# A change to a kernel

A Trainium2 kernel in raw Bass. Each change is traced through the code before it is run; then its result is given, and at the end why.

## The inputs

From the reference program:

~~~python
kernel_name = 'mk_conv_attn_hybrid_d4_conv_nhwc256_r2_5c16b1'
~~~

The reference program's inputs, by name, type and shape:

~~~text
x: float32 [1, 32, 32, 128]
L0_conv_qkv_w: float32 [384, 128]
L0_conv_qkv_b: float32 [384]
L0_conv_proj_w: float32 [128, 128]
L0_conv_proj_b: float32 [128]
L0_conv_rpb: float32 [8, 13, 13]
L1_conv_wq_proj: float32 [128, 128]
L1_conv_bq_proj: float32 [128]
L1_conv_wk_proj: float32 [128, 128]
L1_conv_bk_proj: float32 [128]
L1_conv_wv_proj: float32 [128, 128]
L1_conv_bv_proj: float32 [128]
L1_conv_wq_a: float32 [128, 128]
L1_conv_bq_a: float32 [128]
L1_conv_wk_a: float32 [128, 128]
L1_conv_bk_a: float32 [128]
L1_conv_wv_a: float32 [128, 128]
L1_conv_bv_a: float32 [128]
L1_conv_wo_a: float32 [128, 128]
L1_conv_bo_a: float32 [128]
L1_conv_conv_w: float32 [5, 5, 128, 128]
L1_conv_conv_b: float32 [128]
L1_conv_ln1_g: float32 [128]
L1_conv_ln1_b: float32 [128]
L1_conv_ln2_g: float32 [128]
L1_conv_ln2_b: float32 [128]
L2_attn_Wqkv: float32 [128, 384]
L2_attn_Wproj: float32 [128, 128]
L2_attn_bproj: float32 [128]
L2_ffn_Wr: float32 [128, 8]
L2_ffn_br: float32 [8]
L2_ffn_ln_g: float32 [8, 128]
L2_ffn_ln_b: float32 [8, 128]
L2_ffn_W1: float32 [8, 128, 512]
L2_ffn_b1: float32 [8, 512]
L2_ffn_W2: float32 [8, 512, 128]
L2_ffn_b2: float32 [8, 128]
L3_attn_W_q: float32 [128, 64]
L3_attn_W_k: float32 [128, 64]
L3_attn_W_v: float32 [128, 64]
L3_attn_W_o: float32 [64, 128]
L3_attn_b_o: float32 [128]
L3_ffn_gate_w: float32 [128, 8]
L3_ffn_gate_b: float32 [8]
L3_ffn_w1: float32 [8, 128, 512]
L3_ffn_b1: float32 [8, 512]
L3_ffn_w2: float32 [8, 512, 128]
L3_ffn_b2: float32 [8, 128]
~~~

## The kernel

This version passes the check below. Parts that the changes do not touch are left out, as marked.

~~~python
from contextlib import ExitStack
import concourse.bass as bass
from concourse import mybir
P = 128
IMG = 32
T = IMG * IMG // P
# ... lines 7 to 12 stand in the diff
ACT = mybir.ActivationFunctionType
AX = mybir.AxisListType
NEG = -1.0e30
FMAX = 3.4028234e38
NH8, HD8 = 8, 16
NH4, HD4 = 4, 32
KW = 7
REL = 2 * KW - 1
ROWS = P // IMG
LR = 3 * ROWS
KV = 4
# ... lines 24 to 29 stand in the diff
E = 8
FH = 512
# ... lines 32 to 39 stand in the diff
NVEC = sum(c for _, c in VEC.values())
ROWVEC = ["L0_conv_v_b", "L1_conv_bv_a", "L1_conv_bo_a", "L1_conv_ln1_g", "L1_conv_ln1_b", "L1_conv_ln2_g",
          "L1_conv_ln2_b", "L2_attn_bproj", "L3_attn_b_o"]
NROW = len(ROWVEC) * P + 2 * E
# ... lines 44 to 58 stand in the diff
    "norm_gain": [("ln1_norm_gain", T), ("ln2_norm_gain", T)],
# ... lines 60 to 65 stand in the diff
    "row_maxima": [("n0_nmx", T), ("n1_nmx", HEADS // 2), ("n2_nmx", T), ("n3_nmx", T)],
    "probabilities": [("n0_p", HEADS), ("n1_p", HEADS), ("n2_p", T * NH4), ("n3_p", T)],
# ... lines 68 to 74 stand in the diff
    "projected_ps": [("n0_proj", T), ("n1_proj", T), ("n2_proj", T), ("n3_proj", T)],
    "residual_added": [("n0_add", T), ("n1_add", T), ("n2_add", T), ("n3_add", T)],
}
for _kind, _count in (("lg_ps", 1), ("lg", 1), ("ex", 1), ("cmp", 2 * T), ("cwt_ps", 2), ("cwT", 2), ("b2_ps", 2), ("b2", 2),
# ... lines 79 to 88 left out
def build(nc, A, out):
    with ExitStack() as ctx:
        def sb(name, shape, dt=F32):
            return ctx.enter_context(nc.sbuf_tensor(name, shape, dt))
        sems = {}
        def S(name):
            name = PLACE.get(name, (name, 0))[0]
            if name not in sems:
                sems[name] = ctx.enter_context(nc.semaphore(name))
            return sems[name]
        def at(name, k):
            return S(name), PLACE.get(name, (name, 0))[1] + k
        ps = ctx.enter_context(nc.psum_tensor("ps", [P, 8, HALF], F32))
        ident = sb("ident", [P, P])
        ones = sb("ones", [P, P])
# ... lines 104 to 110 stand in the diff
        first = sb("first", [P, 4 * P + NVEC])
        w0 = first[:, 0:4 * P].rearrange("p (a c) -> p a c", a=4)
# ... lines 113 to 115 left out
        w1 = sb("w1", [P, 7, P])
# ... lines 117 to 120 left out
        w3q = late[:, 4 * P:4 * P + 3 * U].rearrange("p (a u) -> p a u", a=3)
        rout = late[:, 4 * P + 3 * U:].rearrange("p (a e) -> p a e", a=2)
        w3o = sb("w3o", [U, P])
        fw1 = sb("fw1", [P, E, FH])
# ... lines 125 to 138 stand in the diff
        cwT = tabs[0:E, 4 * N:5 * N]
        kvpad = tabs[:, 5 * N:5 * N + (IMG + 4) ** 2].rearrange("p (r w) -> p r w", r=IMG + 4)
        xT = sb("xT", [P, N])
# ... lines 142 to 158 stand in the diff
        rs = sb("rs", [P, 2, 8])
        st = sb("st", [P, T, 6])
# ... lines 161 to 163 left out
        gv = sb("gv", [P, 1])
        grs = sb("grs", [P, 1])
        ve = sb("ve", [P, T])
        rstd = sb("rstd", [P, T])
        loc = sb("loc", [P, 2, T])
        sloc = sb("sloc", [T, 8])
        top8 = sb("top8", [T, 8])
        topi = sb("topi", [T, 8], U32)
# ... lines 172 to 179 stand in the diff
        rsm = sb("rsm", [P, T])
# ... lines 181 to 184 left out
        def row(name):
            k = ROWVEC.index(name) * P
            return rows[:, k:k + P]
        def col(name, i=0):
            k = VEC[name][0] + i
            return vcols[:, k:k + 1]
        def halves(t):
            return t[:, 0:HALF], t[:, HALF:N]
        def n0_lo(t):
            return max(t - 1, 0)
        def n0_hi(t):
            return min(t + 2, T)
# ... lines 197 to 204 left out
        def copied(eng, name, m, every):
            if by_act(m, every):
                eng.wait_ge(*at(f"{name}_pta", (m + 1) // every))
            else:
                eng.wait_ge(*at(f"{name}_ptd", m + 1 - (m + 1) // every))
        block = ctx.enter_context(nc.Block())
        @block.sync
        def _(sp):
            sp.dma_start(xT[:, :], A["xT"]).then_inc(S("x_in"), 16)
            sp.dma_start(first[:, :], A["first"]).then_inc(S("first_in"), 16)
            sp.wait_ge(*at("rpb_zero", 1))
            sp.dma_start(rpbT[0:REL, :, :], A["rpbT"]).then_inc(S("rpb_in"), 16)
            sp.dma_start(rows[:, :], A["rows"].partition_broadcast(P)).then_inc(S("row_in"), 16)
            sp.dma_start(w1[:, :, :], A["w1"]).then_inc(S("w1_in"), 16)
            sp.dma_start(convw[:, :, :], A["convw"]).then_inc(S("conv_in"), 16)
# ... lines 220 to 227 stand in the diff
                sp.wait_ge(*at("m2_fc2", 2 * (e + 1)))
                sp.dma_start(fw2[:, e, :, :], A["m3_w2"][:, e]).then_inc(S("fv_in"), 16)
            for t in range(T):
                sp.wait_ge(*at("y_ready", t + 1))
                sp.dma_start(out_v[:, t, :], aK[:, t, :]).then_inc(S("y_out"), 16)
            sp.wait_ge(*at("y_out", 16 * T))
        @block.gpsimd
        def _(pool):
            link = Chain(pool, S("pool_chain"))
            def select(ap, pattern, base, mult, op=ALU.is_ge, fill=0.0):
                return pool.affine_select(out=ap, in_=ap, pattern=pattern, base=base, channel_multiplier=mult,
                                          compare_op=op, fill=fill)
# ... lines 240 to 254 left out
            select(g, [[4, P // 4], [0, 4]], 3, -1).then_inc(S("gavg_ready"), 1)
# ... lines 256 to 259 left out
                link(pool.memset(rmask[32 * r:32 * r + 32, 0, r + 1:r + 1 + KW], 0.0))
# ... lines 261 to 273 stand in the diff
                link(pool.memset(upper[:, :], 1.0))
                link(select(upper[:, :], [[1, P]], 0, -1))
                link(pool.memset(band[:, :], 0.0))
                link(select(band[:, :], [[-1, P]], 0, 1, ALU.is_ge, NEG))
                link(select(band[:, :], [[1, P]], RADIUS, -1, ALU.is_ge, NEG))
                link(pool.memset(tril8[:, :, :], 1.0))
# ... lines 280 to 294 stand in the diff
                                       src[:, P * t:P * t + P].unsqueeze(1).broadcast_to([P, nh, P]),
# ... lines 296 to 306 stand in the diff
            pool.wait_ge(*at("kvpad_zero", 1))
            for i in range(2):
                pool.tensor_tensor(kvpad[:, 2 + 16 * i:18 + 16 * i, 2:2 + IMG],
# ... lines 310 to 316 stand in the diff
            for t in range(0, T, 4):
                v = aK[:, t:t + 4, :]
                pool.wait_ge(*at("na_norm", t + 4))
                pool.tensor_tensor(v, v, row("L2_attn_bproj").unsqueeze(1).broadcast_to([P, 4, P]),
                                   ALU.add).then_inc(S("xb2_ready"), 1)
# ... lines 322 to 324 left out
            for e in range(E):
                dst = (bT, cT)[e % 2]
# ... lines 327 to 333 left out
            for t in range(0, T, 4):
# ... lines 335 to 337 left out
                pool.tensor_tensor(v, v, bK[:, t:t + 4, :], ALU.add).then_inc(S("xb3_ready"), 1)
            root(8, ve[:, :], rstd[:, :], T)
        @block.scalar
        def _(act):
            def evac2(dst, banks, ready, done, bias=None):
                for i in range(2):
                    act.wait_ge(*at(ready, i + 1))
                    if bias is None:
                        ins = act.activation(halves(dst)[i], ps[:, banks[i], :], ACT.Copy)
# ... lines 347 to 363 stand in the diff
                    act.wait_ge(*at("n0_nmx", t + 1))
                    v = arena_s(t)[:, h, 0:n0_w(n)]
                    act.activation(v, v, ACT.Exp, bias=nmx[:, t, h:h + 1]).then_inc(S("n0_p"), 1)
# ... lines 367 to 380 stand in the diff
                    if n >= 8:
                        act.wait_ge(*at("n1_pt", n - 7))
                    act.activation(pS8[:, n % 8, :], ps[:, n % 4, :], ACT.Exp,
                                   bias=nmx[:, n // 2 % 16, n % 2:n % 2 + 1]).then_inc(S("n1_p"), 1)
# ... lines 385 to 393 stand in the diff
                if s < T:
                    act.wait_ge(*at("n2_nmx", s + 1))
                    for h in range(NH4):
                        v = pS[:, s % 4, P * h:P * h + P]
                        act.activation(v, v, ACT.Exp, bias=nmx[:, s, h:h + 1]).then_inc(S("n2_p"), 1)
                if s >= 4:
                    o_copy("n2", s - 4, 6)
            def expert_layer(pre, func):
                act.wait_ge(*at(f"{pre}_lg", 1))
                act.activation(ex[:, :, :], lg[:, :, :], ACT.Exp).then_inc(S(f"{pre}_ex"), 1)
                for e in range(E):
                    for c in range(2 * FC):
# ... lines 406 to 408 left out
                        act.activation(hid(e)[:, c // 2, HALF * (c % 2):HALF * (c % 2) + HALF], ps[:, c % 4, :], func,
                                       bias=col("L2_ffn_b1" if pre == "m2" else "L3_ffn_b1", FC * e + c // 2)
# ... lines 411 to 423 left out
            for s in range(T + 4):
                if s < T:
# ... lines 426 to 428 left out
                    act.activation(pS[:, 2 * (s % 2):2 * (s % 2) + 2, :], ps[:, 0:2, :], ACT.Exp,
                                   bias=nmx[:, s, 0:1]).then_inc(S("n3_p"), 1)
# ... lines 431 to 441 left out
        def _(pe):
            def mm(dst, lhsT, rhs, start=True, stop=True):
                return pe.matmul(dst, lhsT, rhs, start=start, stop=stop, skip_group_check=True)
            def turn4(bank, srcs, cols=P, rows=P):
                for j, src in enumerate(srcs):
                    ins = pe.transpose(ps[0:rows, bank, cols * j:cols * j + cols], src, ident[0:cols, 0:cols])
                return ins
            def product(ready, banks, w, src, rows=P):
                for i in range(2):
                    mm(ps[0:rows, banks[i], :], w, halves(src)[i]).then_inc(S(ready), 1)
            def values(ready, banks, src, w, n):
                for t in range(T):
                    ins = mm(ps[:, banks[t // 4], n * (t % 4):n * (t % 4) + n], src[:, P * t:P * t + P], w)
# ... lines 455 to 460 left out
            def bias_columns(part):
# ... lines 462 to 466 left out
                for jj in range(16):
                    for r in range(ROWS):
                        ins = mm(ps[32 * r:32 * r + 32, 4 + jj // 4, 128 * (jj % 4):128 * (jj % 4) + NH8 * LR],
                                 shift[:, 16 * part + jj, :], rpbT[:, :, 3 - r:3 - r + LR])
                ins.then_inc(S("bias_ps"), 1)
            bias_columns(0)
            def group_average(i, bank):
# ... lines 474 to 476 left out
                mm(ps[:, bank, 0:2], gavg[:, :], ge[:, :]).then_inc(S("gn_avg"), 1)
            group_average(0, 3)
# ... lines 479 to 500 stand in the diff
                    if s < HEADS:
                        t, h = divmod(s, NH8)
                        if h == 0:
                            pe.wait_ge(*at(f"{name}_qm", t + 1))
                        if s >= 4:
                            pe.wait_ge(*at(s_free, s - 3))
                        scores(t, h, ps[:, s % 4, :]).then_inc(S(f"{name}_s"), 1)
                    m = s - t_lag
                    if 0 <= m < HEADS:
                        pe.wait_ge(*at(f"{name}_p", m + 1))
                        if m >= 2:
# ... lines 512 to 532 stand in the diff
            pe.wait_ge(*at("g1_norm", 2))
            product("l1_qp_ps", (0, 1), w1[:, 0, :], nT)
            pe.wait_ge(*at("gn_read", 2))
# ... lines 536 to 551 stand in the diff
                turn4(2 + i, [halves(nT)[i][:, P * j:P * j + P] for j in range(4)]).then_inc(S("n1t_ps"), 1)
            pe.wait_ge(*at("conv_in", 16))
            pe.wait_ge(*at("kvpad_ready", 2))
            for i in range(2):
                for k in range(25):
                    dy, dx = divmod(k, 5)
                    ins = mm(ps[:, 4 + i, :], convw[:, k, :], kvpad[:, 16 * i + dy:16 * i + dy + 16, dx:dx + IMG],
                             start=k == 0, stop=k == 24)
                ins.then_inc(S("conv_ps"), 1)
            pe.wait_ge(*at("topi_ready", 1))
            for i in range(2):
                pe.wait_ge(*at("gT_ready", i + 1))
                turn4(6 + i, [halves(eT)[i][:, P * j:P * j + P] for j in range(4)]).then_inc(S("gt_ps"), 1)
# ... lines 565 to 582 stand in the diff
            pe.wait_ge(*at("na_T", 2))
            product("n2_q_ps", (2, 3), w2a[:, 0:P], nT)
            product("n2_k_ps", (4, 5), w2a[:, P:2 * P], nT)
            values("n2_v_ps", (6, 7), nT, w2a[:, 2 * P:3 * P], P)
            pe.wait_ge(*at("n2_q", 2))
            pe.wait_ge(*at("n2_k", 2))
            pe.wait_ge(*at("n2_v", 2))
            for s in range(T + 5):
# ... lines 591 to 604 left out
                if 0 <= t < T:
# ... lines 606 to 608 left out
                    for h in range(NH4):
                        ins = mm(ps[:, 4 + t % 2, 33 * h:33 * h + 33], pT[:, t % 4, P * h:P * h + P], vaug4[:, t, h, :])
# ... lines 611 to 736 left out
        def _(dve):
# ... lines 738 to 751 left out
                dve.tensor_scalar(gv[:, :], gv[:, :], -1.0, 1e-5, ALU.mult, ALU.add).then_inc(S("var_ready"), 1)
# ... lines 753 to 764 left out
                dve.tensor_scalar(ve[:, :], mv[:, :, 1], 1e-5, None, ALU.add).then_inc(S("var_ready"), 1)
# ... lines 766 to 777 left out
            def bias_tables(part):
# ... lines 779 to 781 left out
                for k, (tab, l0, l1) in enumerate(((tab_i, 0, LR), (tab_t, ROWS, LR), (tab_b, 0, 8))):
                    for h in range(0, NH8, 4):
                        ins = dve.tensor_tensor(
                            tab[:, h:h + 4, :, 16 * part:16 * part + 16], x[:, h:h + 4, l0:l1, :],
# ... lines 786 to 796 stand in the diff
                    d = dst(i)
                    w = d.shape[1] * d.shape[2] * d.shape[3]
                    src = ps[:, banks[i], 0:w].rearrange("p (t h d) -> p t h d", t=4, h=d.shape[2])
                    if bias is None:
                        ins = dve.tensor_copy(d, src)
                    else:
                        ins = dve.tensor_tensor(d, src, bias.rearrange("p (h d) -> p h d", d=HD8).unsqueeze(1)
# ... lines 804 to 818 stand in the diff
                dve.tensor_tensor(oK[:, t % 2, 0:nh * hd].rearrange("p (h d) -> p h d", h=nh), o[:, :, 0:hd],
# ... lines 820 to 836 stand in the diff
                    tab = tab_t if t == 0 else tab_b if t == T - 1 else tab_i
                    dve.wait_ge(*at("n0_s", s + 1))
                    if t >= 3 and h == 0:
                        dve.wait_ge(*at("n0_pt", NH8 * (t - 2)))
                    if t >= 2 and h == 0:
                        dve.wait_ge(*at("n0_nmx", t - 1))
                    dve.tensor_tensor_reduce(arena_s(t)[:, h, 0:w], ps[:, s % 4, 0:w],
                                             tab[:, h, :, :].rearrange("p l j -> p (l j)"), 1.0, -FMAX,
                                             ALU.add, ALU.max, mx[:, t % 2, h:h + 1]).then_inc(S("n0_sr"), 1)
# ... lines 846 to 853 left out
            for i in range(2):
                dve.wait_ge(*at("l1_kp_ps", i + 1))
                dve.tensor_scalar(halves(bT)[i], ps[:, 2 + i, :], col("L1_conv_bk_proj"), None, ALU.add).then_inc(S("l1_kp"), 1)
            dve.wait_ge(*at("l1_qp", 2))
            dve.wait_ge(*at("l1_kp", 2))
            for i, src in enumerate((aT, bT)):
                dve.tensor_reduce(loc[:, i, :], src[:, :].rearrange("p (t n) -> p t n", t=T), AX.X,
# ... lines 861 to 872 stand in the diff
            dve.max_index(topi[:, :], top8[:, :], sloc[:, :]).then_inc(S("topi_ready"), 1)
            for ready, done, bank, dst, bias in (("x1t_ps", "x1_tok", 0, aK, "L1_conv_ln2_b"),
                                                 ("n1t_ps", "n1_tok", 2, bK, "L1_conv_bo_a"),
                                                 ("gt_ps", "g_tok", 6, cK, "L1_conv_ln1_b")):
                for i in range(2):
# ... lines 878 to 892 stand in the diff
                    if k >= 16:
# ... lines 894 to 901 left out
            def gained_norm(src, row_name, plus, dst, norm):
# ... lines 903 to 907 left out
                for t in range(T):
                    dve.wait_ge(*at(norm + "_gain", t + 1))
                    dve.scalar_tensor_tensor(dst[:, t, :], src[:, t, :], rstd[:, t:t + 1], plus[:, t, :],
                                             ALU.mult, ALU.add).then_inc(S(norm), 1)
# ... lines 912 to 915 left out
            layer_norm(aK, bK, "na_norm")
# ... lines 917 to 922 stand in the diff
                if s < T:
                    dve.wait_ge(*at("n2_s", NH4 * (s + 1)))
# ... lines 925 to 927 left out
                    dve.tensor_tensor(v, ps[:, s % 2, :].rearrange("p (h k) -> p h k", h=NH4),
                                      band[:, :].unsqueeze(1).broadcast_to([P, NH4, P]), ALU.add).then_inc(S("n2_sr"), 1)
# ... lines 930 to 1037 left out
            for t in range(T):
# ... lines 1039 to 1046 left out
                dve.tensor_tensor(aK[:, t, :], aK[:, t, :], y, ALU.add).then_inc(S("y_ready"), 1)
def kernel(**inputs):
# ... lines 1049 to 1051 left out
    a = {name: _np.asarray(v) for name, v in inputs.items()}
    def experts_first(w):
# ... lines 1054 to 1059 stand in the diff
        "first": _np.concatenate([qkv[0].T, qkv[1].T, qkv[2].T, a["L0_conv_proj_w"].T]
                                 + [a[name].reshape(-1, P).T for name in VEC], axis=1),
        "rpbT": _np.pad(a["L0_conv_rpb"].transpose(2, 0, 1), ((0, 0), (0, 0), (1, 1))),
# ... lines 1063 to 1084 left out
~~~

## The check

Each version is built for the chip and then run in the instruction-level simulator with its race detector on. The run must end, and the outputs must be finite and agree with the reference within bounds. A version can fail by a data race, a semaphore race, a deadlock, NaN or inf, wrong values, a read of memory that it has not written, or a refusal by the build. The simulator fills memory that was never written with NaN and refuses most reads of bytes that still belong to an earlier tile.

## Change 1, to the kernel above

~~~diff
--- before.py
+++ after.py
@@ -7,6 +7,7 @@
 N = T * P
 HALF = 512
 F32 = mybir.dt.float32
+F32R = mybir.dt.float32r
 U32 = mybir.dt.uint32
 U8 = mybir.dt.uint8
 ALU = mybir.AluOpType
@@ -24,6 +25,7 @@
 HEADS = T * NH8
 N0_EXP, N0_T, N0_V = 8, 12, 14
 N1_EXP, N1_T, N1_V = 2, 5, 7
+O_COPY, O_TURN, O_NORM, O_BACK, O_TURNED, O_PROJECT, O_ADD = 8, 9, 10, 11, 12, 13, 14
 N0_ACT, N1_ACT = 4, 2
 RADIUS = 32
 U = 64
@@ -32,8 +34,8 @@
 FC = FH // P
 CAP = 160
 VEC = {}
-for _name, _cols in (("L0_conv_qkv_b", 3), ("L0_conv_proj_b", 1), ("L1_conv_bq_proj", 1), ("L1_conv_bk_proj", 1),
-                     ("L1_conv_bv_proj", 1), ("L1_conv_bq_a", 1), ("L1_conv_bk_a", 1),
+for _name, _cols in (("n0_q_b", 4), ("n0_k_b", 4), ("n1_q_b", 4), ("n1_k_b", 4), ("L0_conv_proj_b", 1),
+                     ("L1_conv_bq_proj", 1), ("L1_conv_bk_proj", 1), ("L1_conv_bv_proj", 1),
                      ("L1_conv_conv_b", 1), ("L2_ffn_ln_g", E), ("L2_ffn_ln_b", E), ("L2_ffn_b1", E * FC),
                      ("L3_ffn_b1", E * FC)):
     VEC[_name] = (sum(c for _, c in VEC.values()), _cols)
@@ -44,15 +46,15 @@
 KINDS = {
     "turned_ps": [("x1t_ps", 2), ("n1t_ps", 2), ("gt_ps", 2), ("na_tps", 2), ("nb_tps", 2),
                   ("nn_tps", 2), ("nc_tps", 2), ("nd_tps", 2)],
-    "product_ps": [("n0_q_ps", 2), ("n0_k_ps", 2), ("l1_qp_ps", 2), ("l1_kp_ps", 2),
-                   ("l1_vp_ps", 2), ("l1_qh_ps", 2), ("l1_kh_ps", 2), ("conv_ps", 2),
+    "product_ps": [("l1_qp_ps", 2), ("l1_kp_ps", 2),
+                   ("l1_vp_ps", 2), ("conv_ps", 2),
                    ("n2_q_ps", 2), ("n2_k_ps", 2), ("n3_q_ps", 2), ("n3_k_ps", 2)],
     "values_ps": [("n0_v_ps", 2), ("l1_v_ps", 2), ("n2_v_ps", 2), ("n3_v_ps", 2)],
-    "act_copied": [("n0_k", 2), ("l1_qp", 2),
-                   ("l1_vp", 2), ("l1_kh", 2), ("gT_ready", 2), ("na_T", 2), ("n2_k", 2),
+    "act_copied": [ ("l1_qp", 2),
+                   ("l1_vp", 2), ("gT_ready", 2), ("na_T", 2), ("n2_k", 2),
                    ("nb_T", 2), ("m2_xT", 2), ("nc_T", 2), ("n3_k", 2), ("nd_T", 2)],
-    "dve_made": [("n0_q", 2), ("n0_v", 2), ("l1_kp", 2), ("loc_sum", 2), ("loc_ready", 1),
-                 ("l1_qh", 2), ("l1_v", 2), ("topi_ready", 1), ("x1_tok", 2), ("n1_tok", 2), ("g_tok", 2), ("n2_q", 2), ("n2_v", 2),
+    "dve_made": [("n0_v", 2), ("l1_kp", 2), ("loc_sum", 2), ("loc_ready", 1),
+                 ("l1_v", 2), ("topi_ready", 1), ("x1_tok", 2), ("n1_tok", 2), ("g_tok", 2), ("n2_q", 2), ("n2_v", 2),
                  ("n3_q", 2), ("n3_v", 2)],
     "normalised": [("g0_norm", 2), ("g1_norm", 2)] + [(f"{x}_norm", T) for x in ("ln1", "ln2", "na", "nb", "nn", "nc", "nd")],
     "norm_stats": [(f"{x}_norm_st", T) for x in ("ln1", "ln2", "na", "nb", "nn", "nc", "nd")],
@@ -60,6 +62,13 @@
     "norm_mean": [(f"{x}_norm_mv", T) for x in ("ln1", "ln2", "na", "nb", "nn", "nc", "nd")],
     "pool_made": [("kvpad_zero", 1), ("kvpad_ready", 2), ("xb2_ready", 2),
                   ("xb3_ready", 2)],
+    "stack_ps": [("n0_st_ps", 16), ("n1_st_ps", 16)],
+    "stack_keys": [("n0_xk", 8), ("n1_xk", 8)],
+    "stack_queries": [("n0_xq", 8), ("n1_xq", 8)],
+    "stack_rounded": [("n0_xh", 16), ("n1_xh", 16)],
+    "stacked": [("n0_st", 16), ("n1_st", 16)],
+    "values_turned_ps": [("n0_vt", T), ("n1_vt", T)],
+    "values_copied": [("n0_vc", T), ("n1_vc", T)],
     "queries_split": [("n0_qm", T), ("n1_qm", T), ("n2_qm", T)],
     "scores_ps": [("n0_s", HEADS), ("n1_s", HEADS), ("n2_s", T * NH4), ("n3_s", T)],
     "scores_read": [("n0_sr", HEADS), ("n2_sr", T)],
@@ -68,7 +77,7 @@
     "turned_p_ps": [("n0_pt", HEADS), ("n1_pt", HEADS), ("n2_pt", T), ("n3_pt", 2 * T)],
     "turned_p_act": [("n0_pta", HEADS // N0_ACT), ("n1_pta", HEADS // N1_ACT), ("n3_pta", T)],
     "turned_p_dve": [("n0_ptd", HEADS - HEADS // N0_ACT), ("n1_ptd", HEADS - HEADS // N1_ACT), ("n2_ptd", T), ("n3_ptd", T)],
-    "with_values_ps": [("n0_pv", HEADS), ("n1_pv", HEADS), ("n2_pv", T), ("n3_pv", T)],
+    "with_values_ps": [("n0_pv", HEADS // 4), ("n1_pv", HEADS // 4), ("n2_pv", T), ("n3_pv", T)],
     "output": [("n0_o", T), ("n1_o", T), ("n2_o", T), ("n3_o", T)],
     "turned_output_ps": [("n0_ot", T), ("n1_ot", T), ("n2_ot", T), ("n3_ot", T)],
     "turned_output": [("n0_oT", T), ("n1_oT", T), ("n2_oT", T), ("n3_oT", T)],
@@ -104,7 +113,8 @@
         upper = sb("upper", [P, P])
         band = sb("band", [P, P])
         gavg = sb("gavg", [P, P])
-        mask8 = sb("mask8", [P, NH8])
+        mask2 = sb("mask2", [P, 2])
+        neglo = sb("neglo", [P, 2])
         mask4 = sb("mask4", [P, NH4])
         tril8 = sb("tril8", [P, E, E])
         nhalf = sb("nhalf", [P, 8])
@@ -125,14 +135,16 @@
         fw2 = sb("fw2", [P, E, FC, P])
         fb2 = sb("fb2", [E, 2, P])
         rpbT = sb("rpbT", [33, NH8, REL + 2])
-        shift = sb("shift", [33, IMG, IMG])
+        cT = sb("cT", [P, N])
+        shift = cT[0:33, :].rearrange("p (a b) -> p a b", a=IMG)
         rmask = sb("rmask", [P, 3, LR])
         arena = sb("arena", [P, 9216])
         tabs = sb("tabs", [P, 7168])
         tab_i = tabs[:, 0:3072].rearrange("p (h l j) -> p h l j", h=NH8, l=LR)
         tab_t = tabs[:, 3072:5120].rearrange("p (h l j) -> p h l j", h=NH8, l=8)
         tab_b = tabs[:, 5120:7168].rearrange("p (h l j) -> p h l j", h=NH8, l=8)
-        dT = tabs[:, 0:N]
+        cmp_ = tabs[:, 0:HALF].rearrange("p (t i j) -> p t i j", t=T, i=E)
+        cm2 = tabs[:, HALF:N].rearrange("p (t i j) -> p t i j", t=T, i=E)
         eT = tabs[:, N:2 * N]
         bK = tabs[:, 2 * N:3 * N].rearrange("p (t c) -> p t c", t=T)
         cK = tabs[:, 3 * N:4 * N].rearrange("p (t c) -> p t c", t=T)
@@ -142,17 +154,24 @@
         nT = sb("nT", [P, N])
         aT = sb("aT", [P, N])
         bT = sb("bT", [P, N])
-        cT = sb("cT", [P, N])
         oT = sb("oT", [P, N])
         aK = sb("aK", [P, T, P])
         xK = aK
-        vaug = sb("vaug", [P, T, NH8, HD8 + 1])
-        vaug4 = sb("vaug4", [P, T, NH4, HD4 + 1])
-        vaug1 = sb("vaug1", [P, T, U + 1])
-        qm = sb("qm", [P, 2, NH8, P])
+        VW = NH8 * (HD8 + 1) + 15
+        vaug = sb("vaug", [P, T, VW])
+        vfil = tabs[:, 5 * N:5 * N + 2 * KV * VW].rearrange("p (b r c) -> p b r c", b=2, r=KV)
+        vaug4 = arena[:, 8 * HALF:8 * HALF + T * NH4 * (HD4 + 1)].rearrange("p (t h d) -> p t h d", t=T, h=NH4)
+        vaug1 = tabs[:, 7168 - T * (U + 1):7168].rearrange("p (t d) -> p t d", t=T)
+        qst = fw1[:, :, :].rearrange("p e h -> p (e h)").rearrange("p (g n) -> p g n", g=4)
+        kr = sb("kr", [P, 4, N], F32R)
+        kfil = kr[:, :, :].rearrange("p a n -> p (a n)").rearrange("p (b g n) -> p b g n", b=2, g=4)
+        kst = arena[:, 8 * HALF:8 * HALF + 4 * N].rearrange("p (g n) -> p g n", g=4)
+        qr = sb("qr", [P, 2, NH8, P], F32R)
+        qm = arena[:, 7168:7168 + 2 * NH4 * P].rearrange("p (b h n) -> p b h n", b=2, h=NH4)
+        vsb = sb("vsb", [P, 2, P])
         pS8 = arena[:, 0:8 * HALF].rearrange("p (a k) -> p a k", a=8)
         pS = arena[:, 0:4 * HALF].rearrange("p (a k) -> p a k", a=4)
-        pT = sb("pT", [P, 4, HALF])
+        pT = sb("pT", [P, 8, HALF])
         oK = sb("oK", [P, 2, P])
         mx = sb("mx", [P, 2, 8])
         nmx = sb("nmx", [P, 16, 8])
@@ -172,8 +191,6 @@
         lg = sb("lg", [P, T, E])
         lm = sb("lm", [P, T])
         ex = sb("ex", [P, T, E])
-        cmp_ = sb("cmp", [P, T, E, E])
-        cm2 = sb("cm2", [P, T, E, E])
         rank = sb("rank", [P, T, E])
         cw = sb("cw", [P, T, E])
         sm = sb("sm", [P, T])
@@ -220,8 +237,9 @@
             sp.dma_start(late[:, :], A["late"]).then_inc(S("late_in"), 16)
             sp.dma_start(w3o[:, :], A["w3o"]).then_inc(S("w3_in"), 16)
             sp.dma_start(fb2[:, :, :], A["fb2"]).then_inc(S("fb2_in"), 16)
+            sp.dma_start(fw2[:, :, :, :], A["m2_w2"]).then_inc(S("fw_in"), 16)
+            sp.wait_ge(*at("n1_qm", T))
             sp.dma_start(fw1[:, :, :], A["m2_w1"]).then_inc(S("fw_in"), 16)
-            sp.dma_start(fw2[:, :, :, :], A["m2_w2"]).then_inc(S("fw_in"), 16)
             for e in range(E):
                 sp.wait_ge(*at("m2_fc1", 8 * (e + 1)))
                 sp.dma_start(fw1[:, e, :], A["m3_w1"][:, e]).then_inc(S("fv_in"), 16)
@@ -261,13 +279,30 @@
             link(pool.memset(rmask[:, 1, ROWS:ROWS + KW], 0.0))
             pool.memset(rmask[:, 2, 1:1 + KW], 0.0).then_inc(S("rmask_ready"), 1)
             pool.wait_ge(*at("rmask_ready", 1))
-            for m, nh, hd in ((mask8, NH8, HD8), (mask4, NH4, HD4)):
-                link(pool.memset(m[:, :], 1.0))
-                link(select(m[:, :], [[-hd, nh]], 0, 1))
-                link(select(m[:, :], [[hd, nh]], hd - 1, -1))
-            link(pool.memset(vaug[:, :, :, HD8:HD8 + 1], 1.0))
-            link(pool.memset(vaug4[:, :, :, HD4:HD4 + 1], 1.0))
-            pool.memset(vaug1[:, :, U:U + 1], 1.0).then_inc(S("ones_cols"), 1)
+            def root(i, src, dst, n):
+                pool.wait_ge(*at("var_ready", i + 1))
+                pool.tensor_tensor(dst, src, nhalf[:, 0:n], ALU.pow).then_inc(S("root_ready"), 1)
+                pool.wait_ge(*at("root_ready", i + 1))
+            link(pool.memset(neglo[:, :], 0.0))
+            for q in (1, 3):
+                link(pool.memset(neglo[32 * q:32 * q + 32, 0:1], -1.0))
+            pool.memset(neglo[64:128, 1:2], -1.0).then_inc(S("neglo_ready"), 1)
+            pool.wait_ge(*at("neglo_ready", 1))
+            def round_parts(name):
+                for u in range(16):
+                    pool.wait_ge(*at(f"{name}_xq" if u % 2 else f"{name}_xk", u // 2 + 1))
+                    pool.tensor_copy(pT[:, 4 + u % 4, :].bitcast(F32R), pT[:, u % 4, :]).then_inc(S(f"{name}_xh"), 1)
+                    pool.wait_ge(*at(f"{name}_xh", u + 1))
+            root(0, gv[:, :], grs[:, :], 1)
+            link(pool.memset(mask2[:, :], 1.0))
+            for q in range(4):
+                m = mask2[32 * q:32 * q + 32, :]
+                link(select(m, [[-HD8, 2]], 0, 1))
+                link(select(m, [[HD8, 2]], HD8 - 1, -1))
+            link(pool.memset(mask4[:, :], 1.0))
+            link(select(mask4[:, :], [[-HD4, NH4]], 0, 1))
+            link(select(mask4[:, :], [[HD4, NH4]], HD4 - 1, -1))
+            pool.memset(vaug[:, :, :], 1.0).then_inc(S("ones_cols"), 1)
             pool.wait_ge(*at("ones_cols", 1))
             def small_consts():
                 link(pool.memset(ones[:, :], 1.0))
@@ -280,15 +315,33 @@
                 link(select(tril8[:, :, :], [[1, E], [-1, E]], -1, 0))
                 for i, v in enumerate((0.0, 10000.0, -10000.0)):
                     link(pool.memset(fills[:, i, :], v))
-            def root(i, src, dst, n):
-                pool.wait_ge(*at("var_ready", i + 1))
-                pool.tensor_tensor(dst, src, nhalf[:, 0:n], ALU.pow).then_inc(S("root_ready"), 1)
-                pool.wait_ge(*at("root_ready", i + 1))
+            def split_stacks(name):
+                for t in range(T):
+                    if t == 0:
+                        pool.wait_ge(*at(f"{name}_st", 16))
+                    if t >= 2:
+                        pool.wait_ge(*at(f"{name}_s", NH8 * (t - 1)))
+                    if name == "n1":
+                        for j in range(KV):
+                            r = pool.value_load(topi[t:t + 1, j:j + 1], min_val=0, max_val=T - 1)
+                            pool.tensor_copy(kfil[:, t % 2, :, P * j:P * j + P],
+                                             kst[:, :, bass.ds(r * P, P)]).then_inc(S("k_gathered"), 1)
+                            pool.wait_ge(*at("k_gathered", KV * t + j + 1))
+                            if t >= 2:
+                                pool.wait_ge(*at("n1_pv", 2 * (t - 1)))
+                            pool.tensor_copy(vfil[:, t % 2, j, :],
+                                             vaug[:, bass.ds(r, 1), :]).then_inc(S("v_gathered"), 1)
+                            pool.wait_ge(*at("v_gathered", KV * t + j + 1))
+                    pool.tensor_tensor(qr[:, t % 2, :, :].rearrange("p (g a) n -> p g a n", a=2),
+                                       qst[:, :, P * t:P * t + P].unsqueeze(2).broadcast_to([P, 4, 2, P]),
+                                       mask2[:, :].unsqueeze(1).unsqueeze(3).broadcast_to([P, 4, 2, P]),
+                                       ALU.mult).then_inc(S(f"{name}_qm"), 1)
+                    pool.wait_ge(*at(f"{name}_qm", t + 1))
             def split_heads(name, src, mask, nh, scores, tiles=T):
                 for t in range(tiles):
                     if t == 0:
                         for i in (0, 1):
-                            pool.wait_ge(*at("l1_qh" if name == "n1" else f"{name}_q", i + 1))
+                            pool.wait_ge(*at(f"{name}_q", i + 1))
                     if t >= 2:
                         pool.wait_ge(*at(scores, nh * (t - 1)))
                     pool.tensor_tensor(qm[:, t % 2, 0:nh, :],
@@ -296,11 +349,12 @@
                                        mask[:, :].unsqueeze(2).broadcast_to([P, nh, P]),
                                        ALU.mult).then_inc(S(f"{name}_qm"), 1)
                     pool.wait_ge(*at(f"{name}_qm", t + 1))
-            root(0, gv[:, :], grs[:, :], 1)
+            round_parts("n0")
             small_consts()
-            split_heads("n0", aT, mask8, NH8, "n0_s")
+            split_stacks("n0")
             pool.wait_ge(*at("n0_sr", HEADS))
             pool.memset(kvpad[:, :, :], 0.0).then_inc(S("kvpad_zero"), 1)
+            pool.memset(vaug1[:, :, U:U + 1], 1.0).then_inc(S("ones_cols"), 1)
             root(1, gv[:, :], grs[:, :], 1)
             pool.wait_ge(*at("l1_kp", 2))
             pool.wait_ge(*at("l1_vp", 2))
@@ -310,7 +364,13 @@
                                    halves(bT)[i].rearrange("p (r w) -> p r w", w=IMG),
                                    halves(cT)[i].rearrange("p (r w) -> p r w", w=IMG),
                                    ALU.add).then_inc(S("kvpad_ready"), 1)
-            split_heads("n1", aT, mask8, NH8, "n1_s")
+            round_parts("n1")
+            pool.wait_ge(*at("topi_ready", 1))
+            pool.wait_ge(*at("l1_v", 2))
+            pool.wait_ge(*at("conv_ps", 2))
+            split_stacks("n1")
+            pool.memset(vaug4[:, :, :, HD4:HD4 + 1], 1.0).then_inc(S("ones_cols"), 1)
+            pool.wait_ge(*at("ones_cols", 3))
             root(2, ve[:, :], rstd[:, :], T)
             root(3, ve[:, :], rstd[:, :], T)
             root(4, ve[:, :], rstd[:, :], T)
@@ -347,17 +407,34 @@
                     else:
                         ins = act.activation(halves(dst)[i], ps[:, banks[i], :], ACT.Identity, bias=bias)
                     ins.then_inc(S(done), 1)
+            def stack_keys(name):
+                for k in range(8):
+                    u = 2 * k
+                    act.wait_ge(*at(f"{name}_st_ps", u + 1))
+                    if u >= 4:
+                        act.wait_ge(*at(f"{name}_st", u - 3))
+                    act.activation(pT[:, u % 4, :], ps[:, u % 4, :], ACT.Identity,
+                                   bias=col(f"{name}_k_b", k // 2)).then_inc(S(f"{name}_xk"), 1)
             act.wait_ge(*at("first_in", 16))
-            evac2(bT, (2, 3), "n0_k_ps", "n0_k", col("L0_conv_qkv_b", 1))
+            stack_keys("n0")
             def evac_pT(name, m, w):
                 act.wait_ge(*at(f"{name}_pt", m + 1))
-                if m >= 4:
-                    act.wait_ge(*at(f"{name}_pv", m - 3))
-                act.activation(pT[:, m % 4, 0:w], ps[:, 4 + m % 2, 0:w], ACT.Copy).then_inc(S(f"{name}_pta"), 1)
+                if m >= 8:
+                    act.wait_ge(*at(f"{name}_pv", (m - 8) // 4 + 1))
+                act.activation(pT[:, m % 8, 0:w], ps[:, 4 + m % 2, 0:w], ACT.Copy).then_inc(S(f"{name}_pta"), 1)
             def o_copy(name, t, bank, rows=P):
                 act.wait_ge(*at(f"{name}_ot", t + 1))
                 act.activation(oT[0:rows, P * t:P * t + P], ps[0:rows, bank, 0:P], ACT.Copy).then_inc(S(f"{name}_oT"), 1)
-            for s in range(HEADS + N0_V + 11):
+            def output_steps(name, s):
+                t, r = divmod(s - O_COPY, NH8)
+                if r == 0 and 0 <= t < T:
+                    act.wait_ge(*at(f"{name}_pv", 2 * t + 2))
+                    act.activation(vsb[:, :, :], ps[:, 6 + t % 2, 0:2 * P].rearrange("p (a n) -> p a n", a=2),
+                                   ACT.Copy).then_inc(S(f"{name}_vc"), 1)
+                t, r = divmod(s - O_TURNED, NH8)
+                if r == 0 and 0 <= t < T:
+                    o_copy(name, t, 6 + t % 2)
+            for s in range(HEADS + N0_V + 17):
                 n = s - N0_EXP
                 if 0 <= n < HEADS:
                     t, h = divmod(n, NH8)
@@ -367,14 +444,12 @@
                 m = s - N0_T
                 if 0 <= m < HEADS and by_act(m, N0_ACT):
                     evac_pT("n0", m, n0_w(m))
-                t, r = divmod(s - N0_V - 10, NH8)
-                if r == 0 and 0 <= t < T:
-                    o_copy("n0", t, 6 + t % 2)
+                output_steps("n0", s - N0_V)
             evac2(aT, (0, 1), "l1_qp_ps", "l1_qp", col("L1_conv_bq_proj"))
             evac2(cT, (4, 5), "l1_vp_ps", "l1_vp", col("L1_conv_bv_proj"))
-            evac2(dT, (2, 3), "l1_kh_ps", "l1_kh", col("L1_conv_bk_a"))
+            stack_keys("n1")
             evac2(eT, (4, 5), "conv_ps", "gT_ready", col("L1_conv_conv_b"))
-            for s in range(HEADS + N1_V + 11):
+            for s in range(HEADS + N1_V + 17):
                 n = s - N1_EXP
                 if 0 <= n < HEADS:
                     act.wait_ge(*at("n1_nmx", n // 2 + 1))
@@ -385,9 +460,7 @@
                 m = s - N1_T
                 if 0 <= m < HEADS and by_act(m, N1_ACT):
                     evac_pT("n1", m, HALF)
-                t, r = divmod(s - N1_V - 10, NH8)
-                if r == 0 and 0 <= t < T:
-                    o_copy("n1", t, 6 + t % 2)
+                output_steps("n1", s - N1_V)
             evac2(nT, (0, 1), "na_tps", "na_T")
             evac2(bT, (4, 5), "n2_k_ps", "n2_k")
             for s in range(T + 4):
@@ -479,22 +552,37 @@
             pe.wait_ge(*at("first_in", 16))
             pe.wait_ge(*at("g0_norm", 2))
             pe.wait_ge(*at("gn_read", 1))
-            product("n0_q_ps", (0, 1), w0[:, 0, :], nT)
-            product("n0_k_ps", (2, 3), w0[:, 1, :], nT)
-            pe.wait_ge(*at("n0_q", 2))
+            def stack_products(name, k_src, k_w, q_src, q_w):
+                for u in range(16):
+                    w, src = (q_w, q_src) if u % 2 else (k_w, k_src)
+                    g, i = divmod(u // 2, 2)
+                    if u >= 4:
+                        pe.wait_ge(*at(f"{name}_xq" if u % 2 else f"{name}_xk", (u - 4) // 2 + 1))
+                    for q in range(4):
+                        ins = mm(ps[32 * q:32 * q + 32, u % 4, :], w[:, 32 * g:32 * g + 32], halves(src)[i])
+                    ins.then_inc(S(f"{name}_st_ps"), 1)
+            stack_products("n0", nT, w0[:, 1, :], nT, w0[:, 0, :])
+            pe.wait_ge(*at("n0_xk", 8))
+            pe.wait_ge(*at("n0_xq", 8))
             values("n0_v_ps", (0, 1), nT, w0[:, 2, :], P)
             bias_columns(1)
-            pe.wait_ge(*at("n0_k", 2))
+            pe.wait_ge(*at("n0_st", 16))
             pe.wait_ge(*at("n0_v", 2))
             pe.wait_ge(*at("tab_ready", 6))
             pe.wait_ge(*at("ones_cols", 1))
             def attention(name, scores, s_free, t_lag, v_lag, srcs, values_of, every, project):
-                for s in range(HEADS + v_lag + 12):
-                    t, r = divmod(s - v_lag - 11, NH8)
+                for s in range(HEADS + v_lag + 17):
+                    t, r = divmod(s - v_lag - O_TURN, NH8)
+                    if r == 0 and 0 <= t < T:
+                        pe.wait_ge(*at(f"{name}_vc", t + 1))
+                        for i in range(2):
+                            ins = pe.transpose(ps[:, 6 + t % 2, P * i:P * i + P], vsb[:, i, :], ident[:, :])
+                        ins.then_inc(S(f"{name}_vt"), 1)
+                    t, r = divmod(s - v_lag - O_PROJECT, NH8)
                     if r == 0 and 0 <= t < T:
                         pe.wait_ge(*at(f"{name}_oT", t + 1))
                         project(t, ps[:, 6 + t % 2, 0:P]).then_inc(S(f"{name}_proj"), 1)
-                    t, r = divmod(s - v_lag - 9, NH8)
+                    t, r = divmod(s - v_lag - O_BACK, NH8)
                     if r == 0 and 0 <= t < T:
                         pe.wait_ge(*at(f"{name}_o", t + 1))
                         pe.transpose(ps[:, 6 + t % 2, 0:P], oK[:, t % 2, :], ident[:, :]).then_inc(S(f"{name}_ot"), 1)
@@ -512,21 +600,24 @@
                             copied(pe, name, m - 2, every)
                         turn4(4 + m % 2, srcs(m)).then_inc(S(f"{name}_pt"), 1)
                     m = s - v_lag
-                    if 0 <= m < HEADS:
-                        t, h = divmod(m, NH8)
-                        copied(pe, name, m, every)
+                    if 0 <= m < HEADS and m % 4 == 3:
+                        t, h = divmod(m - 3, NH8)
+                        for i in range(4):
+                            copied(pe, name, m - 3 + i, every)
                         if h == 0 and t >= 2:
                             pe.wait_ge(*at(f"{name}_add", t - 1))
-                        vs = values_of(t, h)
+                        vs = values_of(t)
                         for j, v in enumerate(vs):
-                            ins = mm(ps[:, 6 + t % 2, 17 * h:17 * h + 17], pT[:, m % 4, P * j:P * j + P], v,
-                                     start=j == 0, stop=j == len(vs) - 1)
+                            for i in range(4):
+                                k = (HD8 + 1) * (h + i)
+                                ins = mm(ps[32 * i:32 * i + 32, 6 + t % 2, P * (h // 4):P * (h // 4) + P], v[:, k:k + 32],
+                                         pT[:, (m - 3 + i) % 8, P * j:P * j + P], start=j == 0, stop=j == len(vs) - 1)
                         ins.then_inc(S(f"{name}_pv"), 1)
             def n0_scores(t, h, bank):
-                return mm(bank[:, 0:P * (n0_hi(t) - n0_lo(t))], qm[:, t % 2, h, :], bT[:, P * n0_lo(t):P * n0_hi(t)])
+                return mm(bank[:, 0:P * (n0_hi(t) - n0_lo(t))], qr[:, t % 2, h, :], kr[:, h // 2, P * n0_lo(t):P * n0_hi(t)])
             attention("n0", n0_scores, "n0_sr", N0_T, N0_V,
                       lambda m: [arena_s(m // NH8)[:, m % NH8, P * j:P * j + P] for j in range(n0_w(m) // P)],
-                      lambda t, h: [vaug[:, k, h, :] for k in range(n0_lo(t), n0_hi(t))], N0_ACT,
+                      lambda t: [vaug[:, k, :] for k in range(n0_lo(t), n0_hi(t))], N0_ACT,
                       lambda t, bank: mm(bank, w0[:, 3, :], oT[:, P * t:P * t + P]))
             group_average(1, 2)
             pe.wait_ge(*at("w1_in", 16))
@@ -536,16 +627,15 @@
             product("l1_kp_ps", (2, 3), w1[:, 1, :], nT)
             product("l1_vp_ps", (4, 5), w1[:, 2, :], nT)
             pe.wait_ge(*at("l1_qp", 2))
-            product("l1_qh_ps", (6, 7), w1[:, 3, :], aT)
             pe.wait_ge(*at("l1_kp", 2))
-            product("l1_kh_ps", (2, 3), w1[:, 4, :], bT)
+            stack_products("n1", bT, w1[:, 4, :], aT, w1[:, 3, :])
+            pe.wait_ge(*at("loc_ready", 1))
             pe.wait_ge(*at("l1_vp", 2))
+            mm(ps[0:T, 6, 0:T], loc[:, 0, :], loc[:, 1, :]).then_inc(S("sloc_ps"), 1)
+            pe.wait_ge(*at("n1_xk", 8))
+            pe.wait_ge(*at("n1_xq", 8))
             values("l1_v_ps", (0, 1), cT, w1[:, 5, :], P)
-            pe.wait_ge(*at("loc_ready", 1))
-            pe.wait_ge(*at("l1_qh", 2))
-            mm(ps[0:T, 6, 0:T], loc[:, 0, :], loc[:, 1, :]).then_inc(S("sloc_ps"), 1)
             pe.wait_ge(*at("l1_v", 2))
-            pe.wait_ge(*at("l1_kh", 2))
             for i in range(2):
                 turn4(i, [halves(xT)[i][:, P * j:P * j + P] for j in range(4)]).then_inc(S("x1t_ps"), 1)
             for i in range(2):
@@ -565,18 +655,10 @@
             pe.wait_ge(*at("x1_tok", 2))
             pe.wait_ge(*at("n1_tok", 2))
             pe.wait_ge(*at("g_tok", 2))
-            region = {}
             def n1_scores(t, h, bank):
-                if h == 0:
-                    for j in range(KV):
-                        region[t, j] = pe.value_load(topi[t:t + 1, j:j + 1], min_val=0, max_val=T - 1)
-                for j in range(KV):
-                    ins = mm(bank[:, P * j:P * j + P], qm[:, t % 2, h, :], dT[:, bass.ds(region[t, j] * P, P)])
-                return ins
-            def n1_values(t, h):
-                return [vaug[:, bass.ds(region[t, j], 1), h, :] for j in range(KV)]
+                return mm(bank, qr[:, t % 2, h, :], kfil[:, t % 2, h // 2, :])
             attention("n1", n1_scores, "n1_p", N1_T, N1_V,
-                      lambda m: [pS8[:, m % 8, P * j:P * j + P] for j in range(KV)], n1_values, N1_ACT,
+                      lambda m: [pS8[:, m % 8, P * j:P * j + P] for j in range(KV)], lambda t: [vfil[:, t % 2, j, :] for j in range(KV)], N1_ACT,
                       lambda t, bank: mm(bank, oT[:, P * t:P * t + P], w1[:, 6, :]))
             tokens_to_channels("na_tps", (0, 1), bK, "na_norm")
             pe.wait_ge(*at("late_in", 16))
@@ -786,11 +868,25 @@
                             rmask[:, k, l0:l1].unsqueeze(1).unsqueeze(3).broadcast_to([P, 4, l1 - l0, 16]), ALU.add)
                     ins.then_inc(S("tab_ready"), 1)
             bias_tables(0)
+            def stack_queries(name):
+                for u in range(16 + 3):
+                    if u < 16 and u % 2:
+                        dve.wait_ge(*at(f"{name}_st_ps", u + 1))
+                        if u >= 4:
+                            dve.wait_ge(*at(f"{name}_st", u - 3))
+                        dve.tensor_scalar(pT[:, u % 4, :], ps[:, u % 4, :], col(f"{name}_q_b", u // 4), HD8 ** -0.5,
+                                          ALU.add, ALU.mult).then_inc(S(f"{name}_xq"), 1)
+                    v = u - 3
+                    if v >= 0:
+                        g, i = divmod(v // 2, 2)
+                        dst = qst if v % 2 else kr if name == "n0" else kst
+                        dve.wait_ge(*at(f"{name}_xh", v + 1))
+                        dve.scalar_tensor_tensor(dst[:, g, HALF * i:HALF * i + HALF], pT[:, 4 + v % 4, :],
+                                                 neglo[:, 1 - v % 2:2 - v % 2], pT[:, v % 4, :],
+                                                 ALU.mult, ALU.add).then_inc(S(f"{name}_st"), 1)
             dve.wait_ge(*at("first_in", 16))
-            for i in range(2):
-                dve.wait_ge(*at("n0_q_ps", i + 1))
-                dve.tensor_scalar(halves(aT)[i], ps[:, i, :], col("L0_conv_qkv_b", 0), HD8 ** -0.5,
-                                  ALU.add, ALU.mult).then_inc(S("n0_q"), 1)
+            dve.wait_ge(*at("neglo_ready", 1))
+            stack_queries("n0")
             def evac_values(ready, done, banks, dst, bias=None):
                 for i in range(2):
                     dve.wait_ge(*at(ready, i + 1))
@@ -804,15 +900,20 @@
                                                 .broadcast_to(list(d.shape)), ALU.add)
                     ins.then_inc(S(done), 1)
             dve.wait_ge(*at("row_in", 16))
-            evac_values("n0_v_ps", "n0_v", (0, 1), lambda i: vaug[:, 4 * i:4 * i + 4, :, 0:HD8], row("L0_conv_v_b"))
+            def vaug_heads(i):
+                v = vaug[:, 4 * i:4 * i + 4, 0:NH8 * (HD8 + 1)]
+                return v.rearrange("p t (h d) -> p t h d", h=NH8)[:, :, :, 0:HD8]
+            dve.wait_ge(*at("ones_cols", 1))
+            evac_values("n0_v_ps", "n0_v", (0, 1), vaug_heads, row("L0_conv_v_b"))
             bias_tables(1)
             def evac_pT(name, m, w):
                 dve.wait_ge(*at(f"{name}_pt", m + 1))
-                if m >= 4:
-                    dve.wait_ge(*at(f"{name}_pv", m - 3))
-                dve.tensor_copy(pT[:, m % 4, 0:w], ps[:, 4 + m % 2, 0:w]).then_inc(S(f"{name}_ptd"), 1)
-            def normalise(name, t, bank, nh, hd):
-                o = ps[:, bank, 0:nh * (hd + 1)].rearrange("p (h d) -> p h d", h=nh)
+                if m >= 8:
+                    dve.wait_ge(*at(f"{name}_pv", (m - 8) // 4 + 1))
+                dve.tensor_copy(pT[:, m % 8, 0:w], ps[:, 4 + m % 2, 0:w]).then_inc(S(f"{name}_ptd"), 1)
+            def normalise(name, t, bank, nh, hd, step=None):
+                step = step or hd + 1
+                o = ps[:, bank, 0:nh * step].rearrange("p (h d) -> p h d", h=nh)
                 if t >= 2:
                     dve.wait_ge(*at(f"{name}_ot", t - 1))
                 link(dve.reciprocal(rs[:, t % 2, 0:nh], o[:, :, hd]))
@@ -820,17 +921,17 @@
                                   rs[:, t % 2, 0:nh].unsqueeze(2).broadcast_to([P, nh, hd]),
                                   ALU.mult).then_inc(S(f"{name}_o"), 1)
             dve.wait_ge(*at("tab_ready", 6))
-            for s in range(HEADS + N0_V + 13):
-                t, r = divmod(s - N0_V - 12, NH8)
+            for s in range(HEADS + N0_V + 17):
+                t, r = divmod(s - N0_V - O_ADD, NH8)
                 if r == 0 and 0 <= t < T:
                     dve.wait_ge(*at("n0_proj", t + 1))
                     v = xT[:, P * t:P * t + P]
                     dve.scalar_tensor_tensor(v, ps[:, 6 + t % 2, 0:P], col("L0_conv_proj_b"), v,
                                              ALU.add, ALU.add).then_inc(S("n0_add"), 1)
-                t, r = divmod(s - N0_V - 8, NH8)
+                t, r = divmod(s - N0_V - O_NORM, NH8)
                 if r == 0 and 0 <= t < T:
-                    dve.wait_ge(*at("n0_pv", NH8 * (t + 1)))
-                    normalise("n0", t, 6 + t % 2, NH8, HD8)
+                    dve.wait_ge(*at("n0_vt", t + 1))
+                    normalise("n0", t, 6 + t % 2, NH8, HD8, 32)
                 if s < HEADS:
                     t, h = divmod(s, NH8)
                     w = n0_w(s)
@@ -861,12 +962,8 @@
                                   ALU.add).then_inc(S("loc_sum"), 1)
             dve.wait_ge(*at("loc_sum", 2))
             dve.tensor_scalar(loc[:, :, :], loc[:, :, :], 1.0 / P, None, ALU.mult).then_inc(S("loc_ready"), 1)
-            for i in range(2):
-                dve.wait_ge(*at("l1_qh_ps", i + 1))
-                dve.tensor_scalar(halves(aT)[i], ps[:, 6 + i, :], col("L1_conv_bq_a"), HD8 ** -0.5,
-                                  ALU.add, ALU.mult).then_inc(S("l1_qh"), 1)
-            dve.wait_ge(*at("l1_qh", 2))
-            evac_values("l1_v_ps", "l1_v", (0, 1), lambda i: vaug[:, 4 * i:4 * i + 4, :, 0:HD8], row("L1_conv_bv_a"))
+            stack_queries("n1")
+            evac_values("l1_v_ps", "l1_v", (0, 1), vaug_heads, row("L1_conv_bv_a"))
             dve.wait_ge(*at("sloc_ps", 1))
             link(dve.tensor_copy(sloc[:, :], ps[0:T, 6, 0:T]))
             link(dve.max(top8[:, :], sloc[:, :]))
@@ -878,15 +975,15 @@
                     dve.wait_ge(*at(ready, i + 1))
                     dve.tensor_tensor(dst[:, 4 * i:4 * i + 4, :], ps[:, bank + i, :].rearrange("p (t c) -> p t c", t=4),
                                       row(bias).unsqueeze(1).broadcast_to([P, 4, P]), ALU.add).then_inc(S(done), 1)
-            for s in range(HEADS + N1_V + 13):
-                t, r = divmod(s - N1_V - 12, NH8)
+            for s in range(HEADS + N1_V + 17):
+                t, r = divmod(s - N1_V - O_ADD, NH8)
                 if r == 0 and 0 <= t < T:
                     dve.wait_ge(*at("n1_proj", t + 1))
                     dve.tensor_tensor(bK[:, t, :], ps[:, 6 + t % 2, 0:P], bK[:, t, :], ALU.add).then_inc(S("n1_add"), 1)
-                t, r = divmod(s - N1_V - 8, NH8)
+                t, r = divmod(s - N1_V - O_NORM, NH8)
                 if r == 0 and 0 <= t < T:
-                    dve.wait_ge(*at("n1_pv", NH8 * (t + 1)))
-                    normalise("n1", t, 6 + t % 2, NH8, HD8)
+                    dve.wait_ge(*at("n1_vt", t + 1))
+                    normalise("n1", t, 6 + t % 2, NH8, HD8, 32)
                 if s < HEADS and s % 2 == 1:
                     dve.wait_ge(*at("n1_s", s + 1))
                     k = s // 2
@@ -917,6 +1014,7 @@
             for i in range(2):
                 dve.wait_ge(*at("n2_q_ps", i + 1))
                 dve.tensor_scalar(halves(aT)[i], ps[:, 2 + i, :], HD4 ** -0.5, None, ALU.mult).then_inc(S("n2_q"), 1)
+            dve.wait_ge(*at("ones_cols", 3))
             evac_values("n2_v_ps", "n2_v", (6, 7), lambda i: vaug4[:, 4 * i:4 * i + 4, :, 0:HD4])
             dve.wait_ge(*at("xb2_ready", 2))
             for s in range(T + 5):
@@ -1054,6 +1152,10 @@
         return w.transpose(1, 0, 2)
     def experts_second(w):
         return w.reshape(E, FC, P, P).transpose(2, 0, 1, 3)
+    def stacked(b):
+        return _np.tile(b.reshape(4, 32), (1, 4)).reshape(4 * P)
+    a["n0_q_b"], a["n0_k_b"] = stacked(a["L0_conv_qkv_b"][:P]), stacked(a["L0_conv_qkv_b"][P:2 * P])
+    a["n1_q_b"], a["n1_k_b"] = stacked(a["L1_conv_bq_a"]), stacked(a["L1_conv_bk_a"])
     qkv = a["L0_conv_qkv_w"].reshape(3, P, P)
     laid = {
         "xT": a["x"].reshape(N, P).T,
~~~

### Trace

1. Hunks, in order.
- Constants: `F32R`, step offsets `O_COPY..O_ADD` = 8..14; `VEC` gains four 4-column biases.
- `KINDS`: new stack, `vt` and `vc` counts; `n0_pv` and `n1_pv` become 16.
- Buffers: `shift` inside `cT`, `cmp_`/`cm2` and `vaug1`/`vfil` inside `tabs`, `vaug4`/`qm`/`kst` inside `arena`, `qst` inside `fw1`; new `kr`, `qr`, `vsb`; `pT` has 8 slots.
- SP: `fw1` load after `n1_qm`.
- Pool: `neglo`, `mask2`, `round_parts`, `split_stacks`.
- ACT: `stack_keys`, `output_steps`. PE: `stack_products`, grouped value products, transposes back. DVE: `stack_queries`, `normalise` with step 32.
- Host: tiled biases.

2. Stack arithmetic. Group g holds heads 2g and 2g+1, from `w[:, 32 * g:32 * g + 32]`, repeated on four quadrants. `_np.tile(b.reshape(4, 32), (1, 4))` gives 128 values per group, and the `reshape(-1, P).T` makes group g column g. ACT reads column `k // 2`, DVE `u // 4`; at u=14 and 15 both are 3. `neglo` column 1 (keys) is -1 on quadrants 2 and 3, column 0 (queries) on 1 and 3. `hi * neglo + x` is x or x-hi, so the four quadrants give hi·hi, lo·hi, hi·lo, lo·lo. Scores take `qr[:, t % 2, h, :]` with `kr[:, h // 2, ...]`, and `mask2` keeps 16 of each 32 rows. The algebra holds.

3. Does the stack pipeline wait in a circle? PE u=0..3 fill banks 0..3; u=4 waits `xk` 1, u=5 `xq` 1. ACT writes slot u%4 for even u, DVE for odd u. Pool u=0 waits `xk` 1, u=1 `xq` 1. DVE at u=3 first makes `xq` 2, then handles v=0 after `xh` 1. At u=5 DVE waits `st` 2, made at loop turns 3 and 4. ACT u=4 waits `st` 1. At u=15 DVE waits `st` 12; v=11 ran at turn 14. Turns 16..18 finish v=13..15. No circle.

4. Does Pool overwrite `pT[:, 4 + u % 4, :]` before DVE has read it? Pool u=4 waits `xk` 3, which ACT makes only after `st` 1; odd u goes through `xq`, made after the matching `st`. Covered. Attention then writes `pT` only after `n0_pt`, and PE passed `pe.wait_ge(*at("n0_st", 16))` first.

5. PSUM around the stacks. Layer 0 banks 0..3 follow `gn_read` 1; values in 0,1 follow `xk` 8 and `xq` 8. Layer 1 starts after `l1_qp` 2 and `l1_kp` 2, which free banks 0..3; `sloc` uses bank 6 after `loc_ready`; conv uses 4,5 after `l1_vp` 2. The four writes of one bank go to different column tiles, and the Trainium skill allows these in one bank on disjoint partitions.

6. Grouped value products. `j` is outer and `i` inner, so four accumulations are open in one bank. Does one `start` clear another's bits? Each writes `ps[32 * i:32 * i + 32, ...]`, one quadrant. By the Trainium skill's PSUM page the clear covers the bank on the written quadrants only, so open groups are independent. The second group, h=4, starts after the first has ended in the same quadrant. The last column slice is 17·7+32 = 151 = `VW`; the 15 spare columns are 1.0 from the memset of all `vaug`, so garbage rows 17..31 stay finite.

7. Output chain. `vsb` is [P,2,128] with head 4a+i on rows 32i; the transposes put head h at column 32h. `normalise(..., 32)` views 256 columns as 8×32 and divides by column 16, the ones column. Correct. The second copy overwrites `vsb` only after `pv` 2t+4, issued behind the transposes of t on PE; the skill has matmuls complete in program order.

8. Slots and lockstep. Copy m=8 reuses slot 0 and waits `pv` 1, group m=0..3, issued at PE step 14+3=17; turn m=8 is step 20. Fine. For tile t in layer 0: last `pv` at step 8t+21, copy 22, transposes 23, normalise 24, back 25, `oT` 26, project 27, add 28; `pv` of t+2 starts at 8t+33 and waits `add` t+1. The last tile's add is step 84, within 95. For layer 1 with lag 7 the last add is 77, within 88. ACT at step 8t+15 needs `nmx` for score 8t+13, which PE issued at its step 8t+13, before the transposes at 8t+16. No circle.

9. Gathers. At t>=2 Pool waits `n1_s` 8(t-1), freeing `kfil` and `qr` slot t%2, and `n1_pv` 2(t-1), freeing `vfil`. At t=2 that is `pv` 2, steps 10 and 14, while PE waits `n1_qm` 3 at step 16. PE reads `vfil` after `n1_qm` t+1, which follows every `v_gathered` wait. `topi` and `vaug` are covered by `topi_ready` and `l1_v`. The copy's output is [P,151] and its source `vaug[:, bass.ds(r, 1), :]` is [P,1,151]: equal element counts, unequal ranks. Whether the builder insists on equal ranks does not show; this stays a residual risk.

10. Overlays. `kvpad` is `tabs` 5120..6416, `vfil` 5120..6328 after `conv_ps` 2, `vaug1` 6648..7168 after `n0_sr` 64. `kst` is `arena` 4096..8192, `pS8` 0..4096; `vaug4` (4096..5152) and `qm` (7168..8192) follow the last `k_gathered`. `fw1` is loaded after `n1_qm` 8, the last read of `qst`. `cT` is rewritten only after the tables are built.

11. Does `ones_cols` reach the right reader? Increments 1, 2, 3 are `vaug`, `vaug1`, `vaug4`, all from Pool; DVE waits 1 before `vaug` and 3 before `vaug4`. The moved `fw2` load shares `fw_in` with `fw1`; two loads were already in flight there, and the reader's wait is left out.

12. Operand kinds. Both score operands are `F32R`, written as such: `kr` by DVE, `kfil` and `qr` by Pool. Pool touches no PSUM here.

13. Space in words: added kr 4096, qr 2048, pT 2048, vsb 256, vaug 120, about 11 bias columns; removed shift 1024, vaug4 1056, vaug1 520, qm 2048, cmp 1024: about +2.9K words, 11.6 KB. The known tensors come to roughly 52.1K words against 53,248 (208 KiB). Some declarations are left out, so the total cannot be formed exactly.

14. Weighing: no fault is established. Residual risks are the tight space and the rank of the `vfil` copy, both refusals. The riskiest new access is the reuse of `vfil`, closed by `pool.wait_ge(*at("n1_pv", 2 * (t - 1)))`. The forecast is a pass.

Verdict before the run: it passes the check (chance of passing: 73 in 100).

### Result

The version passed the check.

## Why change 1 passed

A near version was refused by the build:

~~~text
AssertionError: ran out of SBUF while allocating tensor pT (dt.float32[128, 8, 512]); need 16384B, have 8608B (base=220736, top=229344)
  line 1180, in kernel: build(nc, args, out)
  line 174, in build: pT = sb("pT", [P, 8, HALF])
  line 101, in sb: return ctx.enter_context(nc.sbuf_tensor(name, shape, dt))
~~~

From that version to this one (the hunks that bear on the fault; 5 others are left out):

~~~diff
--- before.py
+++ after.py
@@ -158,9 +158,9 @@
         aK = sb("aK", [P, T, P])
         xK = aK
-        VW = NH8 * (HD8 + 1) + 16
+        VW = NH8 * (HD8 + 1) + 15
         vaug = sb("vaug", [P, T, VW])
-        vfil = sb("vfil", [P, 2, KV, VW])
-        vaug4 = sb("vaug4", [P, T, NH4, HD4 + 1])
-        vaug1 = sb("vaug1", [P, T, U + 1])
+        vfil = tabs[:, 5 * N:5 * N + 2 * KV * VW].rearrange("p (b r c) -> p b r c", b=2, r=KV)
+        vaug4 = arena[:, 8 * HALF:8 * HALF + T * NH4 * (HD4 + 1)].rearrange("p (t h d) -> p t h d", t=T, h=NH4)
+        vaug1 = tabs[:, 7168 - T * (U + 1):7168].rearrange("p (t d) -> p t d", t=T)
         qst = fw1[:, :, :].rearrange("p e h -> p (e h)").rearrange("p (g n) -> p g n", g=4)
         kr = sb("kr", [P, 4, N], F32R)
@@ -168,5 +168,5 @@
         kst = arena[:, 8 * HALF:8 * HALF + 4 * N].rearrange("p (g n) -> p g n", g=4)
         qr = sb("qr", [P, 2, NH8, P], F32R)
-        qm = sb("qm4", [P, 2, NH4, P])
+        qm = arena[:, 7168:7168 + 2 * NH4 * P].rearrange("p (b h n) -> p b h n", b=2, h=NH4)
         vsb = sb("vsb", [P, 2, P])
         pS8 = arena[:, 0:8 * HALF].rearrange("p (a k) -> p a k", a=8)
~~~

The tightest place is SBUF space, and it holds because late-used buffers are views of `tabs` and `arena` instead of allocations.

The near version stopped at `pT = sb("pT", [P, 8, HALF])`: 16384 B needed, 8608 B left, short by 7776 B. Before that line it had allocated per partition:
- `vfil`: 2·4·152·4 = 4864 B
- `vaug4`: 8·4·33·4 = 4224 B
- `vaug1`: 8·65·4 = 2080 B
- `qm4`: 2·4·128·4 = 4096 B
- one more column of `vaug`: 32 B

Together these are 15296 B. With `vfil = tabs[...]`, `vaug4 = arena[...]`, `vaug1 = tabs[...]`, `qm = arena[...]` and `VW` ending in `+ 15`, the base before `pT` becomes 205440 by the same count. `pT` then ends at 221824, and 7520 B stay for the tensors declared after it.

The deciding rule comes from the message: the tensor must fit between `base` and `top`. The range that `vfil` shares with `kvpad` is free after `pool.wait_ge(*at("conv_ps", 2))`, and `pool.wait_ge(*at("n1_pv", 2 * (t - 1)))` guards the reuse of `vfil`'s own two slots. The views are first used after their ranges' earlier contents are dead, as the pass in the simulator agrees; chip behaviour is not run.

The trace in hindsight. The forecast was right. Step 13 decided most: its net growth recounts to 8579 − 5672 = 2907 words, and it named space as the tight place. Its total stayed a rough figure, since some declarations are left out. The pass settles that doubt and step 9's doubt about the ranks in the `vfil` copy, as far as build and simulator go. Steps 8 and 9 recount correctly: last adds at steps 84 and 77, and `n1_pv` 2 complete at step 14 before the wait at step 16. Step 11 left the reader's `fw_in` wait to unprinted lines.

To carry over. When a change adds large SBUF buffers and turns others into views, add up bytes per partition in declaration order, through the last tensor declared. Then check that each view's earlier contents are dead before its first write.
